# Filler matmuls around the boundary between two blocks, with the last chunk's value projection moved later in the first block and two more score units issued before the boundary

A Trainium2 kernel in raw Bass, reviewed for correctness before it was run.

## The reference

~~~python
import numpy as np
import jax
import jax.numpy as jnp
def _softmax(x, axis=-1):
    return jax.nn.softmax(x, axis=axis)
def _gelu(x):
    return jax.nn.gelu(x, approximate=True)
def _silu(x):
    return jax.nn.silu(x)
def _sigmoid(x):
    return jax.nn.sigmoid(x)
def _layernorm(x, axis=-1, eps=1e-05):
    m = jnp.mean(x, axis=axis, keepdims=True)
    v = jnp.var(x, axis=axis, keepdims=True)
    return (x - m) / jnp.sqrt(v + eps)
def _scatter_add(tgt, idx, src, axis=0):
    return tgt.at[idx].add(src)
def _segment_sum(src, seg, n):
    return jax.ops.segment_sum(src, seg, n)
kernel_name = 'mk_seq_postln_d1_jaxref_r4_d491ce'
def setup_inputs(seed: int=0):
    np.random.seed(seed)
    _w = jnp.asarray
    def _L0_attn_setup():
        import jax, jax.numpy as jnp
        import numpy as np
        from math import sqrt
        D, H, B, L = (256, 16, 2, 512)
        DK = D // H
        def linear(x, w, b):
            return x @ w.T + b
        def conv1d(x, w, b, padding, groups=1):
            y = jax.lax.conv_general_dilated(x, w, window_strides=(1,), padding=(padding,), dimension_numbers=('NCH', 'OIH', 'NCH'), feature_group_count=groups)
            return y + b[None, :, None]
        key = jax.random.key(seed)
        ks = jax.random.split(key, 26)
        def n(k, shape, s=0.02):
            return jax.random.normal(k, shape, jnp.float32) * s
        return {'x': jax.random.normal(ks[0], (B, L, D), jnp.float32), 'Wq_w': n(ks[1], (D, D)), 'Wq_b': n(ks[2], (D,)), 'Wk_w': n(ks[3], (D, D)), 'Wk_b': n(ks[4], (D,)), 'Wv_w': n(ks[5], (D, D)), 'Wv_b': n(ks[6], (D,)), 'convq_w': n(ks[7], (D, D, 3)), 'convq_b': n(ks[8], (D,)), 'convk_w': n(ks[9], (D, D, 3)), 'convk_b': n(ks[10], (D,)), 'qproj_w': n(ks[11], (D, 2 * D)), 'qproj_b': n(ks[12], (D,)), 'kproj_w': n(ks[13], (D, 2 * D)), 'kproj_b': n(ks[14], (D,)), 'tau1_w': n(ks[15], (2 * D, 1, 3)), 'tau1_b': n(ks[16], (2 * D,)), 'tau2_w': n(ks[17], (H, 2 * D, 1)), 'tau2_b': n(ks[18], (H,)), 'del1_w': n(ks[19], (2 * D, 1, 3)), 'del1_b': n(ks[20], (2 * D,)), 'del2_w': n(ks[21], (H, 2 * D, 1)), 'del2_b': n(ks[22], (H,)), 'out_w': n(ks[23], (D, D)), 'out_b': n(ks[24], (D,))}
    _L0_attn_in = _L0_attn_setup()
    def _L0_ffn_setup():
        import jax, jax.numpy as jnp
        import numpy as np
        BLOCK = 32
        BETA = 4.0
        RANGE_SCALE = 0.5
        FP4_MAX = 6.0
        TINY = 1e-30
        def _fp4_round(a):
            e = jnp.clip(jnp.floor(jnp.log2(jnp.maximum(a, TINY))), 0.0, 2.0)
            step = jnp.exp2(e - 1.0)
            return jnp.round(a / step) * step
        def mxfp4_pseudo_quant(x, delta, block_size=BLOCK, beta=BETA, range_scale=RANGE_SCALE):
            shp = x.shape
            xb = x.reshape(-1, block_size)
            amax = jnp.max(jnp.abs(xb), axis=-1, keepdims=True)
            e = jnp.floor(jnp.log2(jnp.maximum(amax, TINY)))
            scale = jnp.where(amax > 0, jnp.exp2(e - 2.0), 1.0)
            d = range_scale * jnp.tanh(beta * delta)
            scale = scale * jnp.exp2(d)
            xs = xb / scale
            q = jnp.sign(xs) * _fp4_round(jnp.clip(jnp.abs(xs), 0.0, FP4_MAX))
            y = scale * (xs + jax.lax.stop_gradient(q - xs))
            return y.reshape(shp)
        key = jax.random.key(seed)
        ks = jax.random.split(key, 5)
        B, S, D_IN, D_OUT = (4, 2048, 256, 256)
        x = jax.random.normal(ks[0], (B, S, D_IN), dtype=jnp.float32)
        weight = jax.random.normal(ks[1], (D_OUT, D_IN), dtype=jnp.float32) * 0.02
        bias = jax.random.normal(ks[2], (D_OUT,), dtype=jnp.float32) * 0.02
        delta_w = jax.random.normal(ks[3], (D_OUT, D_IN // BLOCK), dtype=jnp.float32) * 0.01
        delta_act = jax.random.normal(ks[4], (1,), dtype=jnp.float32) * 0.01
        return {'x': x, 'weight': weight, 'bias': bias, 'delta_w': delta_w, 'delta_act': delta_act}
    _L0_ffn_in = _L0_ffn_setup()
    _d = {'L0_attn_x': _L0_attn_in['x'], 'L0_attn_Wq_w': _L0_attn_in['Wq_w'], 'L0_attn_Wq_b': _L0_attn_in['Wq_b'], 'L0_attn_Wk_w': _L0_attn_in['Wk_w'], 'L0_attn_Wk_b': _L0_attn_in['Wk_b'], 'L0_attn_Wv_w': _L0_attn_in['Wv_w'], 'L0_attn_Wv_b': _L0_attn_in['Wv_b'], 'L0_attn_convq_w': _L0_attn_in['convq_w'], 'L0_attn_convq_b': _L0_attn_in['convq_b'], 'L0_attn_convk_w': _L0_attn_in['convk_w'], 'L0_attn_convk_b': _L0_attn_in['convk_b'], 'L0_attn_qproj_w': _L0_attn_in['qproj_w'], 'L0_attn_qproj_b': _L0_attn_in['qproj_b'], 'L0_attn_kproj_w': _L0_attn_in['kproj_w'], 'L0_attn_kproj_b': _L0_attn_in['kproj_b'], 'L0_attn_tau1_w': _L0_attn_in['tau1_w'], 'L0_attn_tau1_b': _L0_attn_in['tau1_b'], 'L0_attn_tau2_w': _L0_attn_in['tau2_w'], 'L0_attn_tau2_b': _L0_attn_in['tau2_b'], 'L0_attn_del1_w': _L0_attn_in['del1_w'], 'L0_attn_del1_b': _L0_attn_in['del1_b'], 'L0_attn_del2_w': _L0_attn_in['del2_w'], 'L0_attn_del2_b': _L0_attn_in['del2_b'], 'L0_attn_out_w': _L0_attn_in['out_w'], 'L0_attn_out_b': _L0_attn_in['out_b'], 'L0_ffn_weight': _L0_ffn_in['weight'], 'L0_ffn_bias': _L0_ffn_in['bias'], 'L0_ffn_delta_w': _L0_ffn_in['delta_w'], 'L0_ffn_delta_act': _L0_ffn_in['delta_act']}
    _x0 = _d['L0_attn_x']
    _d['L0_attn_x'] = jax.random.normal(jax.random.fold_in(jax.random.key(seed), 1), (2, 2048, 256), dtype=_x0.dtype)
    del _x0
    return _d
def reference(L0_attn_x, L0_attn_Wq_w, L0_attn_Wq_b, L0_attn_Wk_w, L0_attn_Wk_b, L0_attn_Wv_w, L0_attn_Wv_b, L0_attn_convq_w, L0_attn_convq_b, L0_attn_convk_w, L0_attn_convk_b, L0_attn_qproj_w, L0_attn_qproj_b, L0_attn_kproj_w, L0_attn_kproj_b, L0_attn_tau1_w, L0_attn_tau1_b, L0_attn_tau2_w, L0_attn_tau2_b, L0_attn_del1_w, L0_attn_del1_b, L0_attn_del2_w, L0_attn_del2_b, L0_attn_out_w, L0_attn_out_b, L0_ffn_weight, L0_ffn_bias, L0_ffn_delta_w, L0_ffn_delta_act):
    def _L0_attn_ref(x, Wq_w, Wq_b, Wk_w, Wk_b, Wv_w, Wv_b, convq_w, convq_b, convk_w, convk_b, qproj_w, qproj_b, kproj_w, kproj_b, tau1_w, tau1_b, tau2_w, tau2_b, del1_w, del1_b, del2_w, del2_b, out_w, out_b):
        import jax, jax.numpy as jnp
        import numpy as np
        from math import sqrt
        D, H, B, L = (256, 16, 2, 512)
        DK = D // H
        def linear(x, w, b):
            return x @ w.T + b
        def conv1d(x, w, b, padding, groups=1):
            y = jax.lax.conv_general_dilated(x, w, window_strides=(1,), padding=(padding,), dimension_numbers=('NCH', 'OIH', 'NCH'), feature_group_count=groups)
            return y + b[None, :, None]
        b_, l_, _ = x.shape
        q_in = linear(x, Wq_w, Wq_b).transpose(0, 2, 1)
        Q3 = conv1d(q_in, convq_w, convq_b, (1, 1))
        Q_cat = jnp.concatenate([q_in, Q3], axis=1).transpose(0, 2, 1)
        Q = linear(Q_cat, qproj_w, qproj_b).reshape(b_, l_, H, DK).transpose(0, 2, 1, 3)
        k_in = linear(x, Wk_w, Wk_b).transpose(0, 2, 1)
        K3 = conv1d(k_in, convk_w, convk_b, (1, 1))
        K_cat = jnp.concatenate([k_in, K3], axis=1).transpose(0, 2, 1)
        K = linear(K_cat, kproj_w, kproj_b).reshape(b_, l_, H, DK).transpose(0, 2, 1, 3)
        V = linear(x, Wv_w, Wv_b).reshape(b_, l_, H, DK).transpose(0, 2, 1, 3)
        x_conv = x.transpose(0, 2, 1)
        tau = jax.nn.sigmoid(conv1d(jax.nn.gelu(conv1d(x_conv, tau1_w, tau1_b, (1, 1), groups=D), approximate=False), tau2_w, tau2_b, (0, 0)))
        delta = jax.nn.sigmoid(conv1d(jax.nn.gelu(conv1d(x_conv, del1_w, del1_b, (1, 1), groups=D), approximate=False), del2_w, del2_b, (0, 0)))
        scores = jnp.einsum('bhqd,bhkd->bhqk', Q, K) / sqrt(DK)
        scores = scores * tau[..., None] + delta[:, :, None, :]
        attn = jax.nn.softmax(scores, axis=-1)
        out = jnp.einsum('bhqk,bhkd->bhqd', attn, V)
        out = out.transpose(0, 2, 1, 3).reshape(b_, l_, D)
        return linear(out, out_w, out_b)
    def _L0_ffn_ref(x, weight, bias, delta_w, delta_act):
        import jax, jax.numpy as jnp
        import numpy as np
        BLOCK = 32
        BETA = 4.0
        RANGE_SCALE = 0.5
        FP4_MAX = 6.0
        TINY = 1e-30
        def _fp4_round(a):
            e = jnp.clip(jnp.floor(jnp.log2(jnp.maximum(a, TINY))), 0.0, 2.0)
            step = jnp.exp2(e - 1.0)
            return jnp.round(a / step) * step
        def mxfp4_pseudo_quant(x, delta, block_size=BLOCK, beta=BETA, range_scale=RANGE_SCALE):
            shp = x.shape
            xb = x.reshape(-1, block_size)
            amax = jnp.max(jnp.abs(xb), axis=-1, keepdims=True)
            e = jnp.floor(jnp.log2(jnp.maximum(amax, TINY)))
            scale = jnp.where(amax > 0, jnp.exp2(e - 2.0), 1.0)
            d = range_scale * jnp.tanh(beta * delta)
            scale = scale * jnp.exp2(d)
            xs = xb / scale
            q = jnp.sign(xs) * _fp4_round(jnp.clip(jnp.abs(xs), 0.0, FP4_MAX))
            y = scale * (xs + jax.lax.stop_gradient(q - xs))
            return y.reshape(shp)
        x_q = mxfp4_pseudo_quant(x, delta_act)
        w_q = mxfp4_pseudo_quant(weight, delta_w.reshape(-1, 1))
        return jnp.einsum('bsd,od->bso', x_q, w_q) + bias
    x = L0_attn_x
    x = _layernorm(x + _L0_attn_ref(x, L0_attn_Wq_w, L0_attn_Wq_b, L0_attn_Wk_w, L0_attn_Wk_b, L0_attn_Wv_w, L0_attn_Wv_b, L0_attn_convq_w, L0_attn_convq_b, L0_attn_convk_w, L0_attn_convk_b, L0_attn_qproj_w, L0_attn_qproj_b, L0_attn_kproj_w, L0_attn_kproj_b, L0_attn_tau1_w, L0_attn_tau1_b, L0_attn_tau2_w, L0_attn_tau2_b, L0_attn_del1_w, L0_attn_del1_b, L0_attn_del2_w, L0_attn_del2_b, L0_attn_out_w, L0_attn_out_b), axis=-1)
    x = _layernorm(x + _L0_ffn_ref(x, L0_ffn_weight, L0_ffn_bias, L0_ffn_delta_w, L0_ffn_delta_act), axis=-1)
    return x
_drawn_inputs = setup_inputs
def setup_inputs(seed=0):
    import zlib
    import numpy as np
    out = dict(_drawn_inputs(seed))
    spreads = {}
    factors = {'L0_attn_Wq_w': 8.0,
     'L0_attn_Wq_b': 8.0,
     'L0_attn_Wk_w': 8.0,
     'L0_attn_Wk_b': 64.0,
     'L0_attn_Wv_w': 8.0,
     'L0_attn_Wv_b': 4.495,
     'L0_attn_convq_w': 8.0,
     'L0_attn_convq_b': 8.0,
     'L0_attn_convk_w': 8.0,
     'L0_attn_convk_b': 200.0,
     'L0_attn_qproj_w': 8.0,
     'L0_attn_qproj_b': 8.0,
     'L0_attn_kproj_w': 8.0,
     'L0_attn_kproj_b': 200.0,
     'L0_attn_tau1_w': 25.328,
     'L0_attn_tau1_b': 32.247,
     'L0_attn_tau2_w': 22.442,
     'L0_attn_tau2_b': 63.369,
     'L0_attn_del1_w': 47.131,
     'L0_attn_del1_b': 64.0,
     'L0_attn_del2_w': 46.813,
     'L0_attn_del2_b': 200.0,
     'L0_attn_out_w': 4.512,
     'L0_ffn_bias': 2.919,
     'L0_ffn_delta_w': 3.943,
     'L0_attn_out_b': 5.136}
    for name, (base, spread) in spreads.items():
        noise = np.random.default_rng([zlib.crc32(name.encode()), seed]).standard_normal(out[name].shape)
        drawn = base * np.exp(spread * noise) if base else spread * noise
        out[name] = jnp.asarray(drawn.astype(out[name].dtype))
    for name, factor in factors.items():
        out[name] = (out[name] * factor).astype(out[name].dtype)
    return out
~~~

## The kernel before

This version passed the check below.

Parts that the change does not touch are left out, as marked.

~~~python
from contextlib import ExitStack
import concourse.bass as bass
from concourse import mybir
F32 = mybir.dt.float32
I32 = mybir.dt.int32
F32R = mybir.dt.float32r
BF16 = mybir.dt.bfloat16
ALU = mybir.AluOpType
ACT = mybir.ActivationFunctionType
AX = mybir.AxisListType
P = 128
NB, L, D = 2, 2048, 256
H, DK = 16, 16
CT = D // P
TAPS = 3
LP = L + TAPS - 1
CH = 512
NQ = L // CH
NCHUNK = NB * NQ
TT = CH // P
HG = 4
NG = NB * H // HG
NIT = NG * NQ
KT = L // P
HALF = P // 2
HH = HG // 2
K_PARTS = (0, 0, 1)
Q_PARTS = (0, 1, 0)
TERMS = len(K_PARTS)
ROW_AUG = TERMS * DK
ROW_MAX = ROW_AUG + 2
K_S = ROW_MAX
K_ST = ROW_MAX + 2
VW = DK + 1
ZW = 64
BLOCK = 32
NBLK = D // BLOCK
EPS = 1e-5
TINY = 1e-30
LN2 = 0.6931471805599453
ROOT_START = float(0x5F3759DF)
NEWTON = 3
EXPONENT = 0x7F800000
THREE = ((0, 0), (0, 1), (1, 0))
GROUP_DMAS = 2 * (TERMS + HH * TERMS + 1)
# ... lines 46 to 76 left out
def layer_kernel(nc, t, out):
    dram = lambda name, shape, dt: nc.dram_tensor(name, shape, dt, kind="Internal").ap()
# ... lines 79 to 85 left out
    with ExitStack() as top:
        def sb(ctx, name, shape, dt=F32):
            return ctx.enter_context(nc.sbuf_tensor(name, shape, dt))
        def sem(name):
            return top.enter_context(nc.semaphore(name))
        ps = top.enter_context(nc.psum_tensor("ps", [P, 8, CH], F32))
# ... lines 92 to 101 left out
        def group_load(eng, g, done, cols=slice(0, L)):
# ... lines 103 to 105 left out
            for half in range(2):
                base = HALF * half
                heads = slice(h0 + HH * half, h0 + HH * (half + 1))
                for r in range(TERMS):
                    rows = slice(base + DK * r, base + DK * (r + 1))
                    eng.dma_start(k_set[rows, g % 2, :, cols].bitcast(F32),
                                  k_parts[K_PARTS[r], b, heads, :, cols].rearrange("h d l -> d h l")).then_inc(done, 16)
                    for jh in range(HH):
                        eng.dma_start(q_set[rows, g % 2, chunks, jh, :].bitcast(F32),
                                      q_parts[Q_PARTS[r], b, heads.start + jh, :, cols].rearrange("d (c l) -> d c l", l=CH)).then_inc(done, 16)
                eng.dma_start(k_set[base + ROW_AUG:base + ROW_AUG + 2, g % 2, :, cols].bitcast(F32),
                              delta_parts[:, b, heads, cols]).then_inc(done, 16)
        loads_of = lambda groups: 16 * GROUP_DMAS * (NQ + groups - 1)
        UNITS = HH * TT * NQ
        LEAD = 14
        DEFER = 2
        W_AT, FT_AT = (22, 0), (25, UNITS // 2)
        O_AT = {(28 + n, 8 * a + 5): ("o", n, a) for n in range(3) for a in range(TT)}
# ... lines 124 to 131 left out
        FOLD_AHEAD = LEAD // 4
        FOLD_ORDER = [(qt, jh) for qt in range(TT) for jh in range(HH)]
        o_at = {u[1:]: s for s, (j, u) in enumerate(items) if (j, u) in [(k[0], v) for k, v in O_AT.items()]}
        SLOTS = 2 * KT
# ... lines 136 to 143 left out
        ROWS_INC = 16 * 2 * (P // BLOCK)
        mx = sb(top, "mx", [P, 2, 2, HH, TT, NQ])
        s_full, s_free = sem("s_full"), sem("s_free")
        nm_ready, group_loaded = sem("nm_ready"), sem("group_loaded")
        def rows_of(half, count):
            return slice(HALF * half, HALF * half + count)
        def place_of(j, u):
            if j == 0:
                return u % (HH * TT) // HH, u % HH, u // (HH * TT)
            return u // (HH * NQ), u // NQ % HH, u % NQ
        def s_unit(pe, s):
            j, u = items[s]
            if s >= 2:
                pe.wait_ge(s_free, s - 1)
            g = j // NQ
            qt, jh, kc = place_of(j, u)
            if j == 0 and (qt, jh) == (0, 0):
                pe.wait_ge(group_loaded, 16 * GROUP_DMAS * (kc + 1))
            if u == 0 and j % NQ == 0 and j > 0:
                pe.wait_ge(group_loaded, loads_of(g + 1))
            for half in range(2):
                r = rows_of(half, K_S)
                last = nc.tensor.matmul(ps[:, s_bank(s) + half, :], q_set[r, g % 2, j % NQ, jh, qt * P:(qt + 1) * P],
                                        k_set[r, g % 2, jh, kc * CH:(kc + 1) * CH], start=True, stop=True)
            last.then_inc(s_full, 1)
        def max_unit(dve, s):
            j, u = items[s]
            dve.wait_ge(s_full, s + 1)
            qt, jh, kc = place_of(j, u)
            b0 = s_bank(s)
            nc.vector.tensor_reduce(mx[:, j % 2, :, jh, qt, kc], ps[:, b0:b0 + 2, :], AX.X, ALU.max).then_inc(s_free, 1)
        unit_at = {(j,) + place_of(j, u): s for s, (j, u) in enumerate(items) if isinstance(u, int)}
        def fold(pool, j, n):
            qt, jh = FOLD_ORDER[n]
            done = 2 * (len(FOLD_ORDER) * j + n + 1)
            pool.wait_ge(s_free, unit_at[j, qt, jh, NQ - 1] + 1)
            rows = [((half * HH + jh) * TT + qt, mx[:, j % 2, half, jh, qt]) for half in range(2)]
            for r, parts in rows:
                nc.gpsimd.tensor_scalar(mn[:, r:r + 1], parts[:, 0:1], parts[:, 1:2], parts[:, 2:3], ALU.max, ALU.max).then_inc(mx_folded, 1)
            pool.wait_ge(mx_folded, done)
            for r, parts in rows:
                nc.gpsimd.tensor_scalar(nm[:, r:r + 1], mn[:, r:r + 1], parts[:, 3:4], -1.0, ALU.max, ALU.mult).then_inc(nm_max, 1)
        def split_max(pool, j):
            pool.wait_ge(nm_max, 2 * len(FOLD_ORDER) * (j + 1))
            if j > 0:
                pool.wait_ge(nm_turned, j)
            cols = nm[:].rearrange("p (a r) -> p a r", a=2)
# ... lines 191 to 198 left out
        def rows_store(sp, j):
            sp.wait_ge(nm_turned, j + 1)
            g = j // NQ
            for half in range(2):
                row = HALF * half + ROW_MAX
                rows = q_set[row:row + 2, g % 2, j % NQ].rearrange("t j (q l) -> t (j q) l", q=TT)
                for b in range(P // BLOCK):
                    first = BLOCK * b + BLOCK // 2 * half
                    sp.dma_start(rows[:, :, BLOCK * b:BLOCK * (b + 1)].bitcast(F32), nm_rows[first:first + BLOCK // 2, :].bitcast(F32)).then_inc(rows_set, 16)
        early = top.enter_context(ExitStack())
# ... lines 209 to 230 left out
        W_CONV, W_PROJ = 2 * CT * TAPS * D, 2 * 2 * CT * D
# ... lines 232 to 236 left out
        wv_loaded, wv_high, dw_loaded = sem("wv_loaded"), sem("wv_high"), sem("dw_loaded")
        wv_ready = sem("wv_ready")
        w_loaded = [sem(f"w_loaded{s}") for s in "qk"]
        w_in_loaded = sem("w_in_loaded")
        d_full, d_out = sem("d_full"), sem("d_out")
        m_full, m_out = sem("m_full"), sem("m_out")
        beta_full, bias_set, fd_tanh = sem("beta_full"), sem("bias_set"), sem("fd_tanh")
        fd_loaded, ones_set = sem("fd_loaded"), sem("ones_set")
        mid_ready, tap_done, conv_done, gelu_done = sem("mid_ready"), sem("tap_done"), sem("conv_done"), sem("gelu_done")
        td_full, td_ready = sem("td_full"), sem("td_ready")
        d_high, d_split = sem("d_high"), sem("d_split")
        k_full, k_high, k_split = sem("k_full"), sem("k_high"), sem("k_split")
        q_full, q_evac, q_high, q_split = sem("q_full"), sem("q_evac"), sem("q_high"), sem("q_split")
        v_full, v_evac = sem("v_full"), sem("v_evac")
        k_stored, q_stored = sem("k_stored"), sem("q_stored")
        d_stored, tau_stored, tau_loaded = sem("d_stored"), sem("tau_stored"), sem("tau_loaded")
        N_DW = 8
        v_bank = lambda n, v: 5 if (n, v) == (0, 1) else 2
        TD_BANK = 3
        COMBOS = [(k, c, r) for c in range(CT) for r in range(2) for k in range(2)]
        PAIR_AT = lambda *places: [2 * int(p in places) for p in range(15)]
        PRE_STEP = {2: PAIR_AT(10, 14)} | {n: PAIR_AT(6, 10, 14) for n in range(3, 7)} | {7: PAIR_AT(0, 2, 4, 6, 8, 10, 12)}
        DVE_PLACES = ((0, 1, 2), (3, 4, 5), (6,), (7, 8, 9), (10,), (11, 12, 13), (14,))
        pre_at, PRE = {}, 0
        for n, counts in PRE_STEP.items():
            for place, count in enumerate(counts):
                pre_at[n, place] = range(PRE, PRE + count)
                PRE += count
        def edges(n):
            q = n % NQ
            cols = [(0, slice(1 if q == 0 else 0, CH - 1 if q == NQ - 1 else CH))]
            if q == 0:
                cols.append((1, slice(0, 1)))
            if q == NQ - 1:
                cols.append((2, slice(CH - 1, CH)))
            return cols
        def x_load(eng, n):
            b, lo = n // NQ, n % NQ * CH
            eng.dma_start(x_c[:, n % 2], t["x_t"][:, :, b, lo:lo + CH + TAPS - 1].rearrange("c p l -> p c l")).then_inc(x_loaded[n % 2], 16)
        with nc.Block() as block:
            @block.sync
            def _(sp):
                def store_parts(dst, src, n, o, done):
                    b, lo = n // NQ, n % NQ * CH
                    sp.dma_start(dst[:, b, 2 * HG * o:2 * HG * (o + 1), :, lo:lo + CH].rearrange("t h d l -> (h d) t l"),
                                 src[:, o].bitcast(F32)).then_inc(done, 16)
                for s in (1, 0):
                    side = "qk"[s]
                    sp.dma_start(proj[:, s, CT:], t[f"proj{side}"].rearrange("(a p) o -> p a o", p=P)[:, CT:]).then_inc(w_loaded[s], 16)
                    sp.dma_start(conv[:, s], t[f"conv{side}"].rearrange("(a p) t c -> p a t c", p=P)).then_inc(w_loaded[s], 16)
# ... lines 287 to 293 left out
                for n in range(NCHUNK):
# ... lines 295 to 302 left out
                    if n > 0:
                        sp.wait_ge(q_evac, CT * n)
                    for o in range(CT):
                        src = tau_rows[b, 2 * HG * o:2 * HG * (o + 1), lo:lo + CH].unsqueeze(1).broadcast_to([2 * HG, DK, CH])
# ... lines 307 to 357 left out
            def _(act):
# ... lines 359 to 400 left out
                for n in range(NCHUNK):
# ... lines 402 to 405 left out
                    nc.scalar.activation(td[0:H, :], ps[0:H, TD_BANK, :], ACT.Sigmoid, bias=pw_b[0:H, :])
                    nc.scalar.activation(td[32:32 + H, :], ps[32:32 + H, TD_BANK, :], ACT.Sigmoid, bias=pw_b[32:32 + H, :]).then_inc(td_ready, 1)
                    if n + 1 < NCHUNK:
                        middle(n + 1, range(4))
# ... lines 410 to 422 left out
                    for o in range(CT):
                        act.wait_ge(q_evac, CT * n + o + 1)
                        if n > 0:
                            act.wait_ge(q_stored, 16 * CT * n)
# ... lines 427 to 429 left out
            def _(dve):
                def tap(n, which, js):
                    for j in js:
                        k, c, r = COMBOS[j]
                        y_ = hid[:, k, c, r]
                        dve.wait_ge(mid_ready if which == 0 else tap_done, 8 * n + j + 1)
                        nc.vector.scalar_tensor_tensor(y_, x_c[:, n % 2, c, which:which + CH], dw_w[:, k, c, r, which:which + 1], y_, ALU.mult, ALU.add
                                                       ).then_inc(tap_done if which == 0 else conv_done, 1)
                def k_lows(n, o):
                    dve.wait_ge(k_high, CT * n + o + 1)
# ... lines 440 to 442 left out
                    last.then_inc(k_split, 1)
                def v_bias(n, v):
                    dve.wait_ge(v_full, 2 * n + v + 1)
                    if n == 0:
# ... lines 447 to 450 left out
                def q_scale(n, o):
# ... lines 452 to 455 left out
                    for which, cols in edges(n):
                        last = nc.vector.scalar_tensor_tensor(qx[:, o, cols], ps[:, o, cols], side_bias[:, 0, o, which:which + 1],
                                                              tau_r[:, o, cols], ALU.add, ALU.mult)
                    last.then_inc(q_evac, 1)
                def m_split(s, order):
                    for t_ in range(TAPS):
# ... lines 462 to 488 left out
                for order, s in enumerate((1, 0)):
                    for t_ in range(TAPS):
                        dve.wait_ge(d_full, TAPS * order + t_ + 1)
                        for c in range(CT):
                            src = ps[:, 3 * order + t_, D * c:D * (c + 1)]
                            if t_ == 1:
                                nc.vector.tensor_tensor(d_t[:, s, c, t_, :], src, proj[:, s, c, :], ALU.add).then_inc(d_out, 1)
                            else:
                                nc.vector.tensor_copy(d_t[:, s, c, t_, :], src).then_inc(d_out, 1)
                m_split(1, 0)
# ... lines 499 to 507 left out
                for o in range(CT):
                    k_lows(0, o)
                def pre_max(n, place):
                    for s in (s for p in DVE_PLACES[place] for s in pre_at.get((n, p), ())):
                        j, u = items[s]
                        max_unit(dve, s)
                        if u == DEFER - 1 and j > 0:
                            rows_turn(dve, j - 1)
                for n in range(NCHUNK):
                    more = n + 1 < NCHUNK
                    if more:
                        tap(n + 1, 0, range(4))
                    pre_max(n, 0)
                    if n > 0:
                        k_lows(n, 0)
                    if more:
                        tap(n + 1, 0, range(4, 8))
                    pre_max(n, 1)
                    if n > 0:
                        k_lows(n, 1)
                        v_bias(n, 0)
                    else:
                        side_bias_of(0, 1)
                        v_bias(n, 0)
                    pre_max(n, 2)
                    if more:
                        tap(n + 1, 2, range(4))
                    pre_max(n, 3)
                    v_bias(n, 1)
                    pre_max(n, 4)
                    if more:
                        tap(n + 1, 2, range(4, 8))
                    q_scale(n, 0)
                    pre_max(n, 5)
                    q_scale(n, 1)
                    pre_max(n, 6)
            @block.tensor
            def _(pe):
                half = lambda n: ps[:, n // 2, (n % 2) * D:(n % 2 + 1) * D]
                for order, s in enumerate((1, 0)):
                    pe.wait_ge(w_loaded[s], 32)
                    for t_ in range(TAPS):
                        for c in range(CT):
                            for m in range(CT):
                                last = nc.tensor.matmul(half(6 * order + CT * t_ + c), conv[:, s, m, t_, P * c:P * (c + 1)],
                                                        proj[:, s, CT + m, :], start=(m == 0), stop=(m == CT - 1))
                        last.then_inc(d_full, 1)
                pe.wait_ge(w_in_loaded, 16 * 5)
                for order, s in enumerate((1, 0)):
                    pe.wait_ge(d_out, 6 * (order + 1))
                    for t_ in range(TAPS):
                        for i in range(CT):
                            for c in range(CT):
                                last = nc.tensor.matmul(half(6 * order + CT * t_ + i), w_in[:, s, c, P * i:P * (i + 1)],
                                                        d_t[:, s, c, t_, :], start=(c == 0), stop=(c == CT - 1))
                        last.then_inc(m_full, 1)
                def beta(s, order):
                    for o in range(CT):
                        cols = slice(P * o, P * (o + 1))
                        for k in range(TAPS):
# ... lines 568 to 570 left out
                            for n, (w, v) in enumerate(group):
                                last = nc.tensor.matmul(ps[:, 6 + order, o * 3 + k:o * 3 + k + 1], w, v, start=(n == 0), stop=(n == len(group) - 1))
                    last.then_inc(beta_full, 1)
                def project(n, side, o, done, place):
                    terms = [(c, tap, k) for c in range(CT) for tap in range(TAPS) for k in THREE]
                    for m, (c, tap, (kw, kx_)) in enumerate(terms):
                        mm = nc.tensor.matmul(ps[:, o, :], m_p[:, kw, side, c, tap, P * o:P * (o + 1)], x_p[:, n % 2, kx_, c, tap:tap + CH],
                                              start=(m == 0), stop=(m == len(terms) - 1))
                        if m == len(terms) - 1:
                            mm.then_inc(done, 1)
                        if m % 6 == 5:
                            pre_scores(n, place + m // 6)
                def values(n, v):
                    if n > 0:
                        pe.wait_ge(v_evac, 2 * n + v)
                    for a in range(2):
                        terms = [(c, k) for c in range(CT) for k in THREE]
                        lo = 1 + (2 * v + a) * P
                        for m, (c, (kx_, kw)) in enumerate(terms):
                            last = nc.tensor.matmul(ps[:, v_bank(n, v), D * a:D * (a + 1)], x_p[:, n % 2, kx_, c, lo:lo + P],
                                                    wv_p[:, kw, c, :], start=(m == 0), stop=(m == len(terms) - 1))
                    last.then_inc(v_full, 1)
                def pointwise(n):
                    if n > 0:
                        pe.wait_ge(td_ready, n)
                    for j, (k, c, r) in enumerate(COMBOS):
                        pe.wait_ge(gelu_done, 8 * n + j + 1)
                        last = nc.tensor.matmul(ps[32 * k:32 * k + H, TD_BANK, :], pw_w[:, k, 2 * c + r, :], hid[:, k, c, r, :],
                                                start=(j < 2), stop=(j >= 6))
                    last.then_inc(td_full, 1)
                def pre_scores(n, place):
                    for s in pre_at.get((n, place), ()):
                        s_unit(pe, s)
                beta(1, 0)
                pe.wait_ge(m_out, 2 * TAPS)
                for n in range(NCHUNK):
                    pe.wait_ge(x_ready, n + 1)
                    for o in range(CT):
                        if n > 0:
                            pe.wait_ge(q_evac, CT * (n - 1) + o + 1)
                        project(n, 1, o, k_full, 3 * o)
                    if n == 0:
                        pe.wait_ge(wv_ready, 1)
                    values(n, 0)
                    pre_scores(n, 6)
                    if n == 0:
                        pe.wait_ge(m_out, 4 * TAPS)
                        pe.wait_ge(dw_loaded, 16 * N_DW)
                        pointwise(0)
                    pe.wait_ge(k_split, CT * n + 1)
                    project(n, 0, 0, q_full, 7)
                    if n == 0:
                        beta(0, 1)
                    values(n, 1)
                    pre_scores(n, 10)
                    pe.wait_ge(k_split, CT * n + 2)
                    project(n, 0, 1, q_full, 11)
                    if n + 1 < NCHUNK:
                        pointwise(n + 1)
                    pre_scores(n, 14)
        early.close()
        fw = sb(top, "fw", [P, CT, D])
        fw_p = sb(top, "fw_p", [P, 2, CT, D], F32R)
        wo_t = sb(top, "wo_t", [P, CT, D])
        ident_b = sb(top, "ident_b", [P, P], BF16)
        ones3 = sb(top, "ones3", [P, P], BF16)
        bias3 = sb(top, "bias3", [P, 2, 2, D], BF16)
        bias_in = sb(top, "bias_in", [P, 2, D])
        z = sb(top, "z", [P, NCHUNK, ZW])
        rz = sb(top, "rz", [P, NCHUNK, ZW])
        x_in = sb(top, "x_in", [P, 2, TT, D])
        v_first = v_all[:, 0:KT].rearrange("p k h w -> p (k h w)")
        a_t = [v_first[:, CT * CH * p:CT * CH * (p + 1)].rearrange("p (c q) -> p c q", c=CT) for p in range(2)]
        r_t = [v_first[:, CT * CH * (2 + p):CT * CH * (3 + p)].rearrange("p (c q) -> p c q", c=CT) for p in range(2)]
        v_second = v_all[:, KT:NB * KT].rearrange("p k h w -> p (k h w)")
        CD = TT * D
        z_loaded = [sem(f"z_loaded{k}") for k in range(4)]
        z_stored = [sem(f"z_stored{k}") for k in range(4)]
        z_ready = sem("z_ready")
        a_loaded = [sem(f"a_loaded{p}") for p in range(2)]
        x_in_loaded = [sem(f"x_in_loaded{p}") for p in range(2)]
        a_norm = sem("a_norm")
        A_INC = 16 * (HG + CT)
        Z_SETS = ((0, NQ), (NQ, NQ + 2), (NQ + 2, NQ + 3), (NQ + 3, NCHUNK))
# ... lines 655 to 666 left out
        def chunk_load(sp, n):
            p, k = n % 2, z_set_of(n)
            sp.dma_start(x_in[:, p], t["x"][n * CH:(n + 1) * CH, :].rearrange("(a p) d -> p a d", p=P)).then_inc(x_in_loaded[p], 16)
            for g in range(HG):
                i = n // NQ * (HG * NQ) + g * NQ + n % NQ
                half = slice(64 * (g % 2), 64 * (g % 2) + 64)
                src = att[i].rearrange("(h r) q -> h r q", h=HG)[:, 0:DK, :]
                sp.dma_start(a_t[p][half, g // 2, :], src).then_inc(a_loaded[p], 16)
            sp.wait_ge(z_stored[k], 16 * (Z_SETS[k][1] - Z_SETS[k][0]))
            for c in range(CT):
                src = rz_rows[n, 2 * c:2 * (c + 1)].rearrange("g h q -> (g h) q").unsqueeze(1).broadcast_to([2 * HG, DK, CH])
                sp.dma_start(r_t[p][:, c, :], src).then_inc(a_loaded[p], 16)
        with ExitStack() as s3:
# ... lines 680 to 686 left out
            EARLY, BY_DVE = 3, 5
# ... lines 688 to 710 left out
            AHEAD = 2
            E_BUFS = 4
            ST_BUFS = 3
# ... lines 714 to 726 left out
            TILES = KT * HG
            Z_AT = NIT // NB
            LAST = (NIT - 1) * KT
            PROJECT_AT = {x0 + a: (n, a) for n, x0 in ((3, LAST - 3), (4, LAST + 1), (5, LAST + 10)) for a in range(TT)}
            PVW = CH // 2
            st_bank = lambda n: 1 + n % ST_BUFS
            with nc.Block() as block:
                @block.tensor
                def _(pe):
# ... lines 736 to 741 left out
                    def loaded(n):
                        pe.wait_ge(x_in_loaded[n % 2], 16 * (n // 2 + 1))
                        pe.wait_ge(a_norm, n + 1)
                    def s_item(s):
                        j, u = items[s]
                        if isinstance(u, tuple):
# ... lines 748 to 751 left out
                            if (n, a) == (0, 0):
                                pe.wait_ge(bias_ready, 1)
                            block_of(ps[:, s_bank(s), 0:D], n % 2, a).then_inc(s_full, 1)
                            return
                        if u == "ft":
# ... lines 757 to 763 left out
                        s_unit(pe, s)
                    def st(x, jh):
                        i, kt = x // KT, x % KT
                        g = i // NQ
                        if kt == 0 and jh == 0:
                            pe.wait_ge(rows_set, ROWS_INC * (i + 1))
                        for half in range(2):
# ... lines 771 to 774 left out
                            nc.tensor.matmul(ps[:, st_bank(n), :], k_set[r, g % 2, jh, kt * P:(kt + 1) * P],
                                             q_set[r, g % 2, i % NQ, jh, :], start=True, stop=True).then_inc(st_full, 1)
                    def pv_half(i, kt, part):
                        x = KT * i + kt
# ... lines 779 to 784 left out
                        for h in range(HG):
                            last = nc.tensor.matmul(ps[32 * h:32 * (h + 1), 0, PVW * part:PVW * (part + 1)], v_grp[:, kt, h, :],
                                                    e[:, x % E_BUFS, h * CH + PVW * part:h * CH + PVW * (part + 1)],
                                                    start=(kt == 0 and part == 0), stop=(kt == KT - 1 and part == 1), skip_group_check=True)
                        if part == 1:
                            last.then_inc(pv_done, 1)
# ... lines 791 to 802 left out
                    def transposed(n):
# ... lines 804 to 808 left out
                        if n >= 2:
                            pe.wait_ge(t_evac, 2 * n - 2)
                        dst = ps[:, t_bank(n), :].bitcast(BF16)
                        for a in range(TT):
                            for c in range(CT):
                                col = (a * CT + c) * P
                                last = nc.tensor.transpose(dst[:, col:col + P], xq_of[n % 4][:, a, P * c:P * (c + 1)], ident_b[:])
                        last.then_inc(t_full, 1)
                    def linear(n):
                        if n == 0:
                            pe.wait_ge(fw_ready, 1)
                        if n < 2:
                            pe.wait_ge(y_ready, 5 + n)
                        if n >= 2:
                            pe.wait_ge(out_ready, n - 1)
                        for k in range(2):
                            nc.tensor.matmul(ps[:, f_bank(n) + k, :], ones3[:], bias3[:, 1].rearrange("p r d -> p (r d)"), start=True, stop=False, skip_group_check=True)
                            for a in (2 * k, 2 * k + 1):
                                nc.tensor.matmul(tok(f_bank(n), a), ident_f[:], y_of[n][:, a, :], start=False, stop=False, skip_group_check=True)
                        for a in range(TT):
                            if a % 2 == 0:
                                pe.wait_ge(t_evac, 2 * n + a // 2 + 1)
                            for c in range(CT):
                                for part in range(2):
                                    last = nc.tensor.matmul(tok(f_bank(n), a), xq_t[:, n % 2, a, c, :], fw_p[:, part, c, :], start=False,
                                                            stop=(c == CT - 1 and part == 1), skip_group_check=True)
                            if a % 2:
                                last.then_inc(f_full, 1)
                    for x in range(AHEAD):
                        for jh in range(HH):
                            st(x, jh)
                    issued = PRE
                    for i in range(NIT):
                        goal = items.index((i + 2, LEAD)) if i + 2 < NIT else len(items)
                        due = goal - issued
                        slots = SLOTS * 5 // 8 if i == NIT - 2 else SLOTS
                        first = issued
                        for k in range(KT):
                            x = KT * i + k
                            for jh in range(HH):
                                pv_half(i, k, jh)
                                if x + AHEAD < NIT * KT:
                                    st(x + AHEAD, jh)
                                while issued < first + min(due, due * (2 * k + jh + 1) // slots):
                                    s_item(issued)
                                    issued += 1
                            if x in PROJECT_AT:
                                project(*PROJECT_AT[x])
                    for n in range(NCHUNK):
                        transposed(n)
                        if n == 0:
                            for a in range(TT):
                                project(6, a)
# ... lines 862 to 866 left out
                def _(act):
                    def root_of(k, n):
                        act.wait_ge(mean[k], n + 1 if k else n + 1 - BY_DVE)
                        nc.scalar.activation(std[:, k, n], mv[:, k, n, :, 1], ACT.Sqrt, bias=eps_col[:]).then_inc(root[k], 1)
                    def norm(k, n, bank0, dst, done):
                        act.wait_ge(affine[k], n + 1 if k else n + 1 - BY_DVE)
                        for a in range(TT):
                            last = nc.scalar.activation(dst[:, a], tok(bank0, a), ACT.Identity, scale=rstd[:, k, n, a:a + 1], bias=shift[:, k, n, a:a + 1])
# ... lines 875 to 879 left out
                    def turn(n):
                        for k in range(2):
# ... lines 882 to 884 left out
                            nc.scalar.activation(xq_t[:, n % 2, 2 * k:2 * k + 2].rearrange("p a c q -> p (a c q)"),
                                                 ps[:, t_bank(n), :].bitcast(BF16)[:, 2 * k * D:2 * (k + 1) * D], ACT.Copy).then_inc(t_evac, 1)
                    def evacuate(i):
                        act.wait_ge(pv_done, KT * (i + 1))
                        if i > 0:
                            act.wait_ge(att_stored, 32 * i)
                        nc.scalar.activation(ev[:], ps[:, 0, :], ACT.Copy).then_inc(att_evac, 1)
                    for x in range(NIT * KT):
                        i, kt = x // KT, x % KT
                        if x >= E_BUFS:
                            act.wait_ge(pv_done, x - E_BUFS + 1)
                        for jh in range(HH):
                            for half in range(2):
                                n = HG * x + HH * jh + half
                                h = HH * half + jh
                                act.wait_ge(st_full, n + 1)
                                nc.scalar.activation(e[:, x % E_BUFS, h * CH:(h + 1) * CH], ps[:, st_bank(n), :], ACT.Exp).then_inc(e_ready, 1)
                            if i > 0 and kt == AHEAD - 1 and jh == 0:
                                evacuate(i - 1)
# ... lines 904 to 930 left out
                def _(dve):
                    norm_count = [0, 0]
                    def norm_link(k, instruction):
                        instruction.then_inc(chain_norm[k], 1)
                        norm_count[k] += 1
                        dve.wait_ge(chain_norm[k], norm_count[k])
                    def run_items(first, last):
                        for s in range(first, last):
                            j, u = items[s]
                            if u == "ft":
                                dve.wait_ge(s_full, s + 1)
                                dve.wait_ge(fd_exp, 2)
                                link = chain(dve, chain_fw)
                                link(nc.vector.tensor_scalar(fw[:], ps[:, s_bank(s), :].rearrange("p (i o) -> p i o", i=CT), act_factor[:], 0.25, ALU.mult, ALU.mult))
                                nc.vector.engine_nop().then_inc(s_free, 1)
                                link(high(nc.vector, fw_p[:, 0], fw[:]))
                                low(nc.vector, fw_p[:, 1], fw[:], fw_p[:, 0]).then_inc(fw_ready, 1)
                                continue
                            if isinstance(u, tuple):
                                n, a = u[1:]
                                dve.wait_ge(s_full, s + 1)
                                if n == 2:
                                    dve.wait_ge(v_ready, 4 * NG)
                                nc.vector.tensor_copy(y_of[n][:, a], ps[:, s_bank(s), 0:D]).then_inc(s_free, 1)
                                dve.wait_ge(s_free, s + 1)
                                norm_link(0, nc.vector.bn_stats(stats[:, 0, n, a], y_of[n][:, a]))
                                continue
                            if (j, u) == (Z_AT + 3, 0):
                                z_reciprocal(dve, 0)
                            if u == 0 and j >= 2:
                                dve.wait_ge(nm_max, 2 * len(FOLD_ORDER) * (j - 1))
                            max_unit(dve, s)
                            if u == DEFER - 1:
                                rows_turn(dve, j - 1)
                    W_STEP = 6
                    w_first = items.index(W_AT)
                    cursor = [w_first]
                    run_items(PRE, w_first)
                    dve.wait_ge(ffn_loaded, 16 * 4)
                    dve.wait_ge(bias_ready, 1)
                    w_link = chain(dve, chain_w)
                    def link_and_run(instruction):
                        w_link(instruction)
                        run_items(cursor[0], cursor[0] + W_STEP)
                        cursor[0] += W_STEP
                    quantise(nc, link_and_run, w_quant, fw[:], CT, work[:, 0:CT], scr[:, 0:CT], [m[:, 0:CT * NBLK] for m in small],
                             fd[:].rearrange("p a k -> p (a k)")).then_inc(fq_ready, 1)
                    pace_step = [0]
                    def pace():
                        upto = min(cursor[0] + pace_step[0], len(items))
                        run_items(cursor[0], upto)
                        cursor[0] = upto
                    def moments(k, n):
                        for a in range(TT):
                            if k == 1:
                                if a % 2 == 0:
                                    dve.wait_ge(f_full, 2 * n + a // 2 + 1)
                                src = tok(f_bank(n), a)
                            else:
                                if a % 2 == 0:
                                    dve.wait_ge(o_full, 2 * (n - EARLY) + a // 2 + 1)
# ... lines 992 to 995 left out
                    def gathered(k, n):
                        for a in range(TT):
                            last = nc.vector.bn_aggr(mv[:, k, n, a], stats[:, k, n, a])
                        if k == 1 or n >= BY_DVE:
                            last.then_inc(mean[k], 1)
                        else:
                            norm_link(k, last)
                    def scale_shift(k, n):
                        dve.wait_ge(root[k], n + 1 if k else n + 1 - BY_DVE)
                        norm_link(k, nc.vector.reciprocal(rstd[:, k, n], std[:, k, n]))
                        nc.vector.scalar_tensor_tensor(shift[:, k, n], mv[:, k, n, :, 0], -1.0, rstd[:, k, n], ALU.mult, ALU.mult).then_inc(affine[k], 1)
# ... lines 1007 to 1243 left out
def kernel(**inputs):
# ... lines 1245 to 1267 left out
    t = {k[3:]: nc.dram_tensor(k, v.shape, mybir.dt.from_np(v.dtype), kind="ExternalInput").ap() for k, v in arrays.items()}
    out = nc.dram_tensor("out", (NB * L, D), F32, kind="ExternalOutput").ap()
# ... lines 1270 to 1273 left out
~~~

## The change

The change keeps TensorE busy across the boundary between the projection block and the attention block, so that its clock does not drop while it waits for other engines. `unread` issues matmuls whose results nobody uses, into PSUM banks that are idle at that moment. The last chunk's second `values` call moves behind the last q projection. Two more score units are issued before the boundary and two at the start of the attention block, so `issued` enters the main loop at its steady lead; their maxima are taken in the second block, from `MAX_FROM`.

~~~diff
--- before.py
+++ after.py
@@ -165,8 +165,11 @@
                 r = rows_of(half, K_S)
                 last = nc.tensor.matmul(ps[:, s_bank(s) + half, :], q_set[r, g % 2, j % NQ, jh, qt * P:(qt + 1) * P],
                                         k_set[r, g % 2, jh, kc * CH:(kc + 1) * CH], start=True, stop=True)
             last.then_inc(s_full, 1)
+        def unread(bank, half):
+            r = rows_of(half, K_S)
+            nc.tensor.matmul(ps[:, bank, :], q_set[r, 0, 0, 0, 0:P], k_set[r, 0, 0, 0:CH], start=True, stop=True)
         def max_unit(dve, s):
             j, u = items[s]
             dve.wait_ge(s_full, s + 1)
             qt, jh, kc = place_of(j, u)
@@ -254,15 +257,16 @@
         v_bank = lambda n, v: 5 if (n, v) == (0, 1) else 2
         TD_BANK = 3
         COMBOS = [(k, c, r) for c in range(CT) for r in range(2) for k in range(2)]
         PAIR_AT = lambda *places: [2 * int(p in places) for p in range(15)]
-        PRE_STEP = {2: PAIR_AT(10, 14)} | {n: PAIR_AT(6, 10, 14) for n in range(3, 7)} | {7: PAIR_AT(0, 2, 4, 6, 8, 10, 12)}
+        PRE_STEP = {2: PAIR_AT(10, 14)} | {n: PAIR_AT(6, 10, 14) for n in range(3, 7)} | {7: PAIR_AT(0, 2, 4, 6, 8, 10, 12, 14)}
         DVE_PLACES = ((0, 1, 2), (3, 4, 5), (6,), (7, 8, 9), (10,), (11, 12, 13), (14,))
         pre_at, PRE = {}, 0
         for n, counts in PRE_STEP.items():
             for place, count in enumerate(counts):
                 pre_at[n, place] = range(PRE, PRE + count)
                 PRE += count
+        MAX_FROM = PRE - PRE_STEP[NCHUNK - 1][-1]
         def edges(n):
             q = n % NQ
             cols = [(0, slice(1 if q == 0 else 0, CH - 1 if q == NQ - 1 else CH))]
             if q == 0:
@@ -532,16 +536,20 @@
                     pre_max(n, 2)
                     if more:
                         tap(n + 1, 2, range(4))
                     pre_max(n, 3)
-                    v_bias(n, 1)
+                    if more:
+                        v_bias(n, 1)
                     pre_max(n, 4)
                     if more:
                         tap(n + 1, 2, range(4, 8))
                     q_scale(n, 0)
                     pre_max(n, 5)
                     q_scale(n, 1)
-                    pre_max(n, 6)
+                    if more:
+                        pre_max(n, 6)
+                    else:
+                        v_bias(n, 1)
             @block.tensor
             def _(pe):
                 half = lambda n: ps[:, n // 2, (n % 2) * D:(n % 2 + 1) * D]
                 for order, s in enumerate((1, 0)):
@@ -620,15 +628,22 @@
                     pe.wait_ge(k_split, CT * n + 1)
                     project(n, 0, 0, q_full, 7)
                     if n == 0:
                         beta(0, 1)
-                    values(n, 1)
+                    if n + 1 < NCHUNK:
+                        values(n, 1)
                     pre_scores(n, 10)
                     pe.wait_ge(k_split, CT * n + 2)
                     project(n, 0, 1, q_full, 11)
                     if n + 1 < NCHUNK:
                         pointwise(n + 1)
+                    else:
+                        values(n, 1)
                     pre_scores(n, 14)
+                pe.wait_ge(q_evac, CT * NCHUNK)
+                for _ in range(8):
+                    for half in range(2):
+                        unread(half, half)
         early.close()
         fw = sb(top, "fw", [P, CT, D])
         fw_p = sb(top, "fw_p", [P, 2, CT, D], F32R)
         wo_t = sb(top, "wo_t", [P, CT, D])
@@ -833,12 +848,17 @@
                                     last = nc.tensor.matmul(tok(f_bank(n), a), xq_t[:, n % 2, a, c, :], fw_p[:, part, c, :], start=False,
                                                             stop=(c == CT - 1 and part == 1), skip_group_check=True)
                             if a % 2:
                                 last.then_inc(f_full, 1)
+                    issued = PRE
                     for x in range(AHEAD):
                         for jh in range(HH):
                             st(x, jh)
-                    issued = PRE
+                            for n in range(4 if x == 0 else 2):
+                                unread(0, n % 2)
+                            if jh == 1:
+                                s_item(issued)
+                                issued += 1
                     for i in range(NIT):
                         goal = items.index((i + 2, LEAD)) if i + 2 < NIT else len(items)
                         due = goal - issued
                         slots = SLOTS * 5 // 8 if i == NIT - 2 else SLOTS
@@ -964,9 +984,9 @@
                                 rows_turn(dve, j - 1)
                     W_STEP = 6
                     w_first = items.index(W_AT)
                     cursor = [w_first]
-                    run_items(PRE, w_first)
+                    run_items(MAX_FROM, w_first)
                     dve.wait_ge(ffn_loaded, 16 * 4)
                     dve.wait_ge(bias_ready, 1)
                     w_link = chain(dve, chain_w)
                     def link_and_run(instruction):
~~~

## The check

The check is the build for the chip, then a run in the instruction-level simulator with its race detector on. The run must end, and the outputs must be finite and agree with the reference within bounds. The ways it can end:

A. it passes
B. a data race: two accesses to the same memory (SBUF, PSUM or DRAM) that nothing orders, a PSUM bank conflict among them
C. a semaphore race: a wait that different increments can meet, or an increment or clear that is not ordered with a wait and can change what the wait sees
D. deadlock or hang: instructions wait on each other for ever, whether the build finds the cycle, the simulator stops, or the run times out
E. NaN or inf turns up in an output or on the way
F. wrong values: finite, but they differ from the reference by more than the check allows
G. a read of memory that was never written or still holds another tile's data, or an access out of bounds
H. the build refuses the kernel: no space, an operand or instruction that the hardware rules do not allow, or a check of the builder such as low-precision accumulation
I. the chip stops the program with an error

## The review, before the run

**Counts.** `PRE` was 4 + 24 + 14 = 42 and is now 44; `MAX_FROM` is 42. In chunk 7 the units are 28..43, and place 14 holds 42 and 43. VectorE skips `pre_max(7, 6)`, so `s_free` ends the first block at 42. `s_unit(43)` needs `s_free` >= 42. `max_unit(41)` supplies it in `pre_max(7, 5)`, which comes before `q_scale(7, 1)`. No cycle there.

In the second block VectorE opens with `run_items(MAX_FROM, w_first)`. `s_full` is already 44, so maxima 42 and 43 run at once. `s_item(44)` needs `s_free` 43 and `s_item(45)` needs 44; both arrive. `issued` becomes 46, which is `(1, LEAD)`, so `due` is 32 for i = 0. Before `st(16, 0)`, 46 + 28 = 74 items are issued, past item (2, 1) at 65 that `rows_turn(1)` needs.

**Pool folds.** `fold(1, 2)` waits for `s_free` 44, now reached only in the second block. A Pool body in the first block that chose its folds by `PRE` would hang at the block end. Pool bodies are not shown. The fold cannot have been there before either, when `PRE` was 42, and it can be there now only if the choice follows `PRE`. Small risk.

**Moved `values(7, 1)`.** It waits for `v_evac` 15, given after `v_bias(7, 0)`, which VectorE runs earlier. It writes bank 2. `v_bias(7, 1)` waits for `v_full` 16 and now follows `q_scale(7, 1)`. After that TensorE needs from VectorE only `s_free` 42 and `q_evac` 16, both given before `v_bias(7, 1)`, so there is no loop. No chunk 9 exists to overwrite its `x_p` slot.

**First filler, banks 0 and 1.** The last readers are the `q_scale` calls. `pe.wait_ge(q_evac, CT * NCHUNK)` is 16, the full count. `unread(half, half)` keeps each row half in its own bank.

**Second filler, bank 0.** Score transposes use banks 1..3 through `st_bank`. The score units' banks must keep units 42 and 43 over the boundary, and the filler writes only bank 0. The first reader of bank 0 is `evacuate(0)`, after `pv_done` 16, later in TensorE order.

The filler sets the written-bits of bank 0. `pv_half` at kt = 0, part 0 has `start=True` on all four quadrants, which clears the whole 2 KiB bank there, so part 1 with `start=False` overwrites. Every later iteration already depends on this. `pv_half` also writes the unused partitions 17..31 of each quadrant, with zeros.

**Filler operands.** `q_set[r, 0, 0, 0, 0:P]` and `k_set[r, 0, 0, 0:CH]` are the operands of unit 0, whose `group_loaded` wait TensorE has passed. K_S = 50, so rows 50 and 51 written by `rows_store` stay out. Group 1 loads into set 1; group 2 can reuse set 0 only after much later TensorE work. Shapes equal those of `s_unit`.

**Least trusted line.** `unread(0, n % 2)` alternates row tiles 0 and 64 into one bank, with nothing between neighbours. The Trainium skill's PSUM page says two TensorE writes from different row tiles of one tiling mode into one bank and quadrant raise a collision on silicon. `s_unit` gives each half its own bank, and `st` rotates three banks, so the older code never did this back to back.

Whether it fails here depends on whether the race detector models row-tile overlap inside one engine. `s_unit` signals both halves with one increment on the second matmul and passed, so TensorE order across row tiles is accepted at least for completion. The values are unread and overwritten, so no numeric error follows in a run that executes matmuls in order. It remains a real hazard; `unread(0, 0)` would avoid it.

**Numerics.** The real products and their order of accumulation are unchanged.

Chances: A 0.58, B 0.24, C 0.02, D 0.09, E 0.01, F 0.02, G 0.02, H 0.01, I 0.01.

Forecast: A

## The result

The version failed with a data race.

~~~text
PsumBankConflict: PSUM bank conflict (core 0): PE WRITE(ps) and the earlier PE WRITE(ps) both use PSUM bank 0, partitions 0-31, and nothing orders them: the earlier instruction is PE instruction #1019 and engine PE is only synchronized with PE instructions through #1016. PSUM collision: two Tensor Engine matmuls from different row tiles (stationary operands at SBUF partitions 0 and 64, tiling mode 64x128) write the same PSUM bank quadrant (partitions 0-127 and 0-127) without ordering. The PE array runs different row tiles of one tiling mode concurrently; on trn2 this is NRT error 1004 (PSUM_COLLISION) at 4 or more fp32 columns per matmul and silently wrong sums at 1-2 columns. Order the two with a semaphore wait, or put them on different banks. (neuron-cc's scheduler fences such pairs, in a pass concourse does not run; Tile serializes the accesses to each PSUM bank.)
Prior Instruction I-2664 :  PE Matmult out=[dt.float32@ps_set:[[4096, 128], [1, 512]]] in=[dt.float32r@k_set_set:[[8192, 50], [1, 512]], dt.float32r@q_set_set:[[8192, 50], [1, 128]]] start_tensor_calc=True stop_tensor_calc=True tile_size=(64, 128) tile_position=(0, 0) 
Current Instruction I-2665 :  PE Matmult out=[dt.float32@ps_set:[[4096, 128], [1, 512]]] in=[dt.float32r@k_set_set+524288:[[8192, 50], [1, 512]], dt.float32r@q_set_set+524288:[[8192, 50], [1, 128]]] start_tensor_calc=True stop_tensor_calc=True tile_size=(64, 128) tile_position=(64, 0) 
Prior Instruction Traceback:
  File 
~~~

## The repair

A later version passed the same check. Against the failing version:

~~~diff
--- before.py
+++ after.py
@@ -847,20 +847,20 @@
                                 for part in range(2):
                                     last = nc.tensor.matmul(tok(f_bank(n), a), xq_t[:, n % 2, a, c, :], fw_p[:, part, c, :], start=False,
                                                             stop=(c == CT - 1 and part == 1), skip_group_check=True)
                             if a % 2:
                                 last.then_inc(f_full, 1)
                     issued = PRE
                     for x in range(AHEAD):
                         for jh in range(HH):
                             st(x, jh)
-                            for n in range(4 if x == 0 else 2):
-                                unread(0, n % 2)
+                            for _ in range(4 if x == 0 else 2):
+                                unread(0, 0)
                             if jh == 1:
                                 s_item(issued)
                                 issued += 1
                     for i in range(NIT):
                         goal = items.index((i + 2, LEAD)) if i + 2 < NIT else len(items)
                         due = goal - issued
                         slots = SLOTS * 5 // 8 if i == NIT - 2 else SLOTS
                         first = issued
                         for k in range(KT):
~~~

## Why

The fault is in the second filler, which the change puts after each `st(x, jh)` at the start of the attention block:

`for n in range(4 if x == 0 else 2):`
`unread(0, n % 2)`

In `unread`, the argument `half` chooses the operand rows through `rows_of(half, K_S)`, and `bank` is passed separately. `K_S` is `ROW_MAX`, which is `ROW_AUG + 2` = 50, so half 0 reads SBUF partitions 0 to 49 and half 1 reads partitions 64 to 113. These are two row tiles of the PE array. Both calls write all 128 partitions of bank 0 over 512 columns.

Inside one group of fillers no wait stands between one `unread` and the next, and `unread` neither waits on nor raises a semaphore. Program order is the only thing between the two writes. The array may run different row tiles of one tiling mode at the same time, so program order does not keep them apart.

The message matches this line. Both instructions write `ps_set` with no offset, which is bank 0. A row of `q_set` or `k_set` is 8192 elements, and the later instruction's operands start at +524288 = 64 × 8192, which is partition 64 of set 0, column 0. Those are the operands of `unread(0, 1)`. The earlier instruction has no offset, as `unread(0, 0)` has. The tool gives `tile_position=(0, 0)` and `tile_position=(64, 0)` with `tile_size=(64, 128)`.

No other printed code can be the later instruction:

- The first filler is `unread(half, half)`, so half 1 goes only to bank 1.
- `s_unit` writes half 1 to `s_bank(s) + half`, which is bank 1 or above for any valid bank.
- `st` writes banks 1 to 3 through `st_bank`.

Each group has an even number of fillers, 4 or 2, and alternates the row tile on every step, so several neighbouring pairs have the same defect. The traceback is cut off, so the trip that the tool stopped at is not counted out here.

The repair changes the call to `unread(0, 0)`. Every filler in this place then uses row tile 0. The conflict is defined between different row tiles, and matmuls of one row tile follow each other in program order. This removes the concurrent write itself, so it is a cure and does not only silence the check. Renaming the loop variable from `n` to `_` has no effect of its own.

The rest of the change stays as it was in the version that passed: the first filler, the moved `values(n, 1)`, the larger `PRE`, `MAX_FROM` and the two early `s_item` calls. None of them caused the failure.

Keeping both row tiles and giving each its own bank, as the first filler does, should also remove the conflict where a second idle bank exists (not run). Whether fillers on one row tile keep the PE clock up as well as fillers on two is not settled by anything shown.

## On a chip

The fault would do harm on a chip. The Trainium skill's PSUM page says that two TensorE writes from different row tiles of one tiling mode into one bank and quadrant raise error 1004 at four or more fp32 columns per matmul, and these write 512. That the results are never read does not help, because the writes themselves collide.

## The review in hindsight

The review named the exact line, the hazard and the repair that was later used, `unread(0, 0)`, and then forecast A with only 0.24 on B.

The step that went wrong is the weight put on this sentence, which speaks only of completion: "`s_unit` signals both halves with one increment on the second matmul and passed, so TensorE order across row tiles is accepted at least for completion." `s_unit` writes its halves to `s_bank(s) + half`, two different banks, so its passing says nothing about two row tiles in one bank. The review had itself noted that `s_unit` gives each half its own bank and that the older code never did this back to back. By that reading the passing version had not tested the case.

The next sentence, that the values "are unread and overwritten, so no numeric error follows in a run that executes matmuls in order", is no fault as to values, but it does not bear on B. A bank collision is about the two writes meeting, not about who reads the result. With a documented hardware error, no wait between the two calls and a race detector in the check, the finding should have decided the forecast.

## What to carry to other kernels

When matmuls on fewer than 128 rows are added, list the start partition of the operands and the PSUM bank for each pair that no wait orders, neighbours or not. Two different row tiles of one tiling mode that write one quadrant of one bank need a wait on the earlier matmul's completion or an explicit drain between them, or separate banks, even when the output is thrown away. A pattern that passed with one bank per row tile is no evidence for the same pattern on a shared bank.
